# A change to a kernel

A Trainium2 kernel in raw Bass. Each change is traced through the code before it is run; then its result is given, and at the end why.

## The inputs

From the reference program:

~~~python
kernel_name = 'mk_gnn_ffn_d2_gnn_r32_7d6529'
~~~

The reference program's inputs, by name, type and shape:

~~~text
x: float32 [512, 512]
src: int32 [16384]
dst: int32 [16384]
edge_attr_16: float32 [16384, 16]
edge_weight: float32 [16384]
L0_gnn_Wq: float32 [512, 512]
L0_gnn_bq: float32 [512]
L0_gnn_Wk: float32 [512, 512]
L0_gnn_bk: float32 [512]
L0_gnn_Wv: float32 [512, 512]
L0_gnn_bv: float32 [512]
L0_gnn_Wo: float32 [512, 512]
L0_gnn_bo: float32 [512]
L0_gnn_We: float32 [16, 8]
L0_gnn_be: float32 [8]
L0_ffn_router_w: float32 [512, 8]
L0_ffn_router_b: float32 [8]
L0_ffn_gate_up_proj: float32 [8, 512, 2048]
L0_ffn_gate_up_proj_bias: float32 [8, 2048]
L0_ffn_down_proj: float32 [8, 1024, 512]
L0_ffn_down_proj_bias: float32 [8, 512]
L1_gnn_ln_gamma: float32 [512]
L1_gnn_ln_beta: float32 [512]
L1_gnn_cheb_W: float32 [5, 512, 512]
L1_gnn_cheb_b: float32 [512]
L1_gnn_lin_W: float32 [512, 512]
L1_gnn_lin_b: float32 [512]
L1_ffn_Wr: float32 [8, 512]
L1_ffn_br: float32 [8]
L1_ffn_W1: float32 [8, 512, 1024]
L1_ffn_b1: float32 [8, 1024]
L1_ffn_W2: float32 [8, 1024, 512]
L1_ffn_b2: float32 [8, 512]
~~~

## The kernel

This version passes the check below. Parts that the changes do not touch are left out, as marked.

~~~python
from contextlib import ExitStack
import concourse.bass as bass
from concourse import mybir
from concourse.alu_op_type import AluOpType as ALU
ACT = mybir.ActivationFunctionType
F32 = mybir.dt.float32
F16 = mybir.dt.float16
I32 = mybir.dt.int32
U32 = mybir.dt.uint32
AX_X = mybir.AxisListType.X
P = 128
X_SCALE = 16.0
W_SCALE = 256.0
XW_BACK = 1.0 / (X_SCALE * W_SCALE)
# ... lines 15 to 17 left out
B_SCALE = 64.0
LN_EPS = 1e-5
SHARE = 4096.0
class Chain:
    def __init__(self, eng, sem):
        self.eng, self.sem, self.base, self.k = eng, sem, 0, 0
# ... lines 24 to 26 left out
    def link(self, ins):
        self.k += 1
        ins.then_inc(self.sem, 1)
        self.eng.wait_ge(self.sem, self.base + self.k)
def build_network(nc, a, out):
    N, D = a["x"].shape
    T = N // P
    K = D // P
    C = a["src"].shape[0] // P
    H = a["be"].shape[0]
    HD = D // H
    NG = 32
    GN = N // NG
    GP = P // GN
    NE = a["router_b"].shape[0]
    J = a["chunks0"].shape[1]
    W = 64
    S = 160
    TAIL = S - P
    MORE = 2 * N // (S + 1)
    PASSES = NE + MORE
    OFF = 256
    assert D == 512 and N == 512 and T == 4 and C % 8 == 0 and GN * H == P and J == 8 and NE == 8
    ctx = ExitStack()
    with ctx:
        def sb(name, shape, dt):
            return ctx.enter_context(nc.sbuf_tensor(name, shape, dt))
        def sem(name):
            return ctx.enter_context(nc.semaphore(name))
        KB = 256
# ... lines 57 to 59 left out
        r_work = sb("r_work", [P, 28 * KB], F32)
        r_mid = sb("r_mid", [P, 16 * KB], F32)
        x_sb = sb("x_sb", [P, T, D], F32)
        r_xT = sb("r_xT", [P, 8 * KB], F32)
        r_lap = sb("r_lap", [P, 8 * KB], F32)
        diag = sb("diag", [P, T, P], F32)
        def view(region, start_kb, n, dt, pattern=None, **sizes):
            per = 2 if dt == F16 else 1
            ap = region[:, int(start_kb * KB):int(start_kb * KB) + n // per]
            if dt != F32:
                ap = ap.bitcast(dt)
            return ap.rearrange(pattern, **sizes) if pattern else ap
        xT_hi = view(r_xT, 0, K * N, F16, "p (k n) -> p k n", k=K)
        xT_lo = view(r_xT, 4, K * N, F16, "p (k n) -> p k n", k=K)
        adj = view(r_split, 40, T * N, F32, "p (t n) -> p t n", t=T)
        lap_hi = view(r_lap, 0, T * N, F16, "p (t n) -> p t n", t=T)
        lap_lo = view(r_lap, 4, T * N, F16, "p (t n) -> p t n", t=T)
# ... lines 77 to 83 stand in the diff
        qkvo_hi = [view(r_gnn, 8 * m, K * D, F16, "p (k n) -> p k n", k=K) for m in range(4)]
        qkvo_lo = [view(r_gnn, 8 * m + 4, K * D, F16, "p (k n) -> p k n", k=K) for m in range(4)]
        v_sb = view(r_mid, 0, T * D, F32, "p (t d) -> p t d", t=T)
        score = view(r_mid, 8, T * P, F32, "p (t h k) -> p t h k", t=T, h=H)
        iota_i = view(r_mid, 10, N, F32).bitcast(I32)
        eb_f = view(r_mid, 12, C * H, F32, "p (c h) -> p c h", h=H)
        dl_hot = view(r_gnn, 32, C * GN, F16, "p (c g) -> p c g", g=GN)
        eb_2 = [view(r_gnn, 4 * s, C * H * 2, F16, "p (c h two) -> p c h two", h=H, two=2) for s in range(2)]
        bv_bc = view(r_gnn, 40, D, F32)
        bo_bc = view(r_gnn, 42, D, F32)
        we_b = view(r_gnn, 44, EC * H, F32)
        be_bc = view(r_gnn, 45, H, F32)
        src_i = view(r_gnn, 46, C, F32).bitcast(I32)
        dst_i = view(r_gnn, 46.5, C, F32).bitcast(I32)
        w_f = view(r_gnn, 47, C, F32)
        src_r = view(r_mid, 8, P, F32)
        dst_r = view(r_mid, 8.5, P, F32)
        rel_r = view(r_mid, 9, P, F32)
        GC = 4
        src_hot = [view(r_work, 14 * b, GC * N, F16, "p (c n) -> p c n", c=GC) for b in range(2)]
# ... lines 104 to 111 stand in the diff
        oT_hi = [view(r_work, 16 + 2 * b, K * P, F16, "p (k n) -> p k n", k=K) for b in range(2)]
        oT_lo = [view(r_work, 17 + 2 * b, K * P, F16, "p (k n) -> p k n", k=K) for b in range(2)]
        lap_f = [view(r_gnn, 2 * t, N, F32) for t in range(T)]
        gl_b = [view(r_work, 0.625 * b, S, F32) for b in range(2)]
        ac_b = [view(r_work, 1.25 + 0.625 * b, S, F32) for b in range(2)]
        ah_b = [view(r_work, 2.5 + 0.3125 * b, S, F16) for b in range(4)]
        al_b = [view(r_work, 3.75 + 0.3125 * b, S, F16) for b in range(4)]
        yT = view(r_work, 5, K * S, F32, "p (k s) -> p k s", k=K)
        xg_hi = [view(r_work, 8 + 8 * b, K * S, F16, "p (k s) -> p k s", k=K) for b in range(2)]
        xg_lo = [view(r_work, 9.25 + 8 * b, K * S, F16, "p (k s) -> p k s", k=K) for b in range(2)]
        to_slot = view(r_work, 10.5, T * S, F16, "p (t s) -> p t s", t=T)
        y_sb = view(r_work, 12, 2 * D, F32, "p (s d) -> p s d", s=2)
        xn_hi = view(r_mid, 8, T * D, F16, "p (t d) -> p t d", t=T)
        xn_lo = view(r_mid, 12, T * D, F16, "p (t d) -> p t d", t=T)
# ... lines 126 to 133 left out
        bk = [view(r_mid, 8 * b, T * D, F32, "p (t d) -> p t d", t=T) for b in range(2)]
        bk_hi = view(r_work, 0, T * D, F16, "p (t d) -> p t d", t=T)
        bk_lo = view(r_work, 4, T * D, F16, "p (t d) -> p t d", t=T)
        xT_f = [view(r_work, 2 * k, N, F32) for k in range(K)]
        out_t = [view(r_work, 16 + 2 * t, D, F32) for t in range(T)]
        iota_n = sb("iota_n", [P, N], F16)
        ident = sb("ident", [P, P], F32)
        ones = sb("ones", [P, P], F32)
        mask = sb("mask", [P, GP], F32)
        mask2 = sb("mask2", [P, 2], F32)
        iota_e = sb("iota_e", [P, 8], F32)
        zeros = sb("zeros", [P, P], F16)
        span = sb("span", [C, 3], F32)
        base_i = view(r_lap, 3, C, F32)[0:1, :].bitcast(I32)
        flag_f = sb("flag_f", [1, 2], F32)
        flag_i = sb("flag_i", [1, 1], I32)
        src_f = view(r_lap, 0, C, F32)
        dst_f = view(r_lap, 0.5, C, F32)
        dl_h = view(r_lap, 2.5, C, F16)
        w_hi = view(r_lap, 1, C, F32)
        w_lo = view(r_lap, 1.5, C, F32)
# ... lines 155 to 160 left out
        hmax = sb("hmax", [P, T, H], F32)
        hsum = sb("hsum", [P, T, H], F32)
# ... lines 163 to 166 left out
        cols = sb("cols", [P, 4, K], F32)
        rows = [view(r_mid, 0.5 * i, P, F32) for i in range(2)]
# ... lines 169 to 175 left out
        bias = [sb(f"bias{f}", [P, PASSES, cols_of[f]], F32) for f in range(2)]
        bias_sel = [view(r_work, 24, MORE * cols_of[f] * NE, F32, "p (i c e) -> p i c e", i=MORE, c=cols_of[f])
                    for f in range(2)]
        b_out = [view(r_mid, 1 + 2 * f, D, F32)[0:NE, :] for f in range(2)]
# ... lines 180 to 218 left out
        x_dram = [nc.dram_tensor(f"x_dram{f}", [N + 1 + S, D], F32, kind="Internal").ap() for f in range(2)]
        pb = [ctx.enter_context(nc.psum_tensor(f"pb{i}", [P, 512], F32)) for i in range(8)]
# ... lines 221 to 226 left out
        base_ready = sem("base_ready")
# ... lines 228 to 237 left out
        eb_psum = sem("eb_psum")
        xt_psum = sem("xt_psum")
        xf_ready = sem("xf_ready")
        xhi_ready = sem("xhi_ready")
        xlo_ready = sem("xlo_ready")
        qw_hi = sem("qw_hi")
        qw_lo = sem("qw_lo")
        qk_psum = sem("qk_psum")
        qk_ready = sem("qk_ready")
# ... lines 247 to 255 stand in the diff
        logits_ready = sem("logits_ready")
        exp_ready = sem("exp_ready")
        prob_ready = sem("prob_ready")
        probT_psum = sem("probT_psum")
        probT_ready = sem("probT_ready")
        o_psum = sem("o_psum")
# ... lines 262 to 297 left out
        class Expert:
# ... lines 299 to 333 left out
            def hi(self, c):
                return view(r_split, 6 * (c % J), self.chunk, F16)
            def lo(self, c):
# ... lines 337 to 345 left out
        ex = [Expert(f) for f in range(2)]
        AHEAD = 4
        LAG = 3
        block = ctx.enter_context(nc.Block())
        def bc(ap, pos, n):
            shape = list(ap.shape)
            u = ap.unsqueeze(pos)
            shape.insert(pos, n)
            return u.to_broadcast(shape)
# ... lines 355 to 377 left out
        def _(sp):
            sp.dma_start(x_sb[:, :, :], a["x"].rearrange("(t p) d -> p t d", p=P)).then_inc(x_in, 16)
            for dst, name in ((src_i, "src"), (dst_i, "dst"), (w_f, "edge_weight")):
                sp.dma_start(dst, a[name].rearrange("(c p) -> c p", p=P)).then_inc(edges_in, 16)
# ... lines 382 to 430 left out
            sp.wait_ge(ex[0].y_free, last + 2)
# ... lines 432 to 434 left out
            sp.wait_ge(ex[0].whi, last * J + (J + AHEAD))
            sp.wait_ge(ex[0].wlo, last * J + (J + AHEAD))
# ... lines 437 to 449 left out
            sp.wait_ge(ex[1].y_free, last + 2)
            sp.dma_start(out, x_dram[1][1:N + 1, :]).then_inc(out_done, 16)
            sp.wait_ge(out_done, 16)
        @block.gpsimd
        def _(pool):
            nc.gpsimd.memset(ident[:, :], 0.0).then_inc(iota_step, 1)
            nc.gpsimd.memset(mask[:, :], 1.0).then_inc(iota_step, 1)
            nc.gpsimd.memset(zeros[:, :], 0.0).then_inc(tables, 1)
            nc.gpsimd.iota(iota_i, pattern=[[1, N]], base=0, channel_multiplier=0).then_inc(iota_step, 1)
# ... lines 459 to 461 left out
            nc.gpsimd.affine_select(out=mask[:, :], in_=mask[:, :], compare_op=ALU.is_ge, fill=0.0,
                                    base=0, pattern=[[-GN, GP]], channel_multiplier=1).then_inc(iota_step, 1)
            pool.wait_ge(iota_step, 4)
            nc.gpsimd.affine_select(out=mask[:, :], in_=mask[:, :], compare_op=ALU.is_ge, fill=0.0,
                                    base=GN - 1, pattern=[[GN, GP]], channel_multiplier=-1).then_inc(tables, 1)
            nc.gpsimd.tensor_copy(iota_n[:, :], iota_i).then_inc(tables, 1)
            nc.gpsimd.tensor_copy(iota_e[:, :], iota_i[:, 0:8]).then_inc(tables, 1)
            nc.gpsimd.memset(neg_half[:, :], -0.5).then_inc(tables, 1)
            nc.gpsimd.memset(ones[:, :], 1.0).then_inc(tables, 1)
# ... lines 471 to 485 left out
            nc.gpsimd.iota(spare_i[:, :], pattern=[[P, 2]], base=N + 1, channel_multiplier=1).then_inc(rank_step, 1)
# ... lines 487 to 494 left out
            def send_back(f, e):
# ... lines 496 to 510 left out
                pool.indirect_dma_start(x_dram[f], bass.IndirectOffsetOnAxis(ap=rows_i[:, e, 0:1], axis=0),
                                        y_sb[:, 0, :], None, compute_op=ALU.add).then_inc(x.y_sent, 16)
                pool.indirect_dma_start(x_dram[f], bass.IndirectOffsetOnAxis(ap=rows_i[0:TAIL, e, 1:2], axis=0),
# ... lines 514 to 516 left out
            def send_all(f):
                nc.gpsimd.memset(settled[:, f, 0:1], 0.0).then_inc(ex[f].y_free, 1)
# ... lines 519 to 521 left out
                with pool.If(n > 0):
                    for i in range(MORE):
                        with pool.If(n > i):
# ... lines 525 to 533 left out
        def _(act):
# ... lines 535 to 541 left out
            for dst, name in ((bv_bc, "bv"), (bo_bc, "bo"), (be_bc, "be"), (rt_b[0][:, :], "router_b"), (rt_b[1][:, :], "br")):
                act.dma_start(dst, a[name].partition_broadcast(P)).then_inc(small_in, 16)
# ... lines 544 to 547 left out
            def x_hi(n):
                for k in range(K):
                    act.wait_ge(xt_psum, K * n + k + 1)
                    nc.scalar.activation(xT_hi[:, k, :], pb[4 + k][:, :], ACT.Copy, scale=X_SCALE)\
                        .then_inc(xhi_ready, 1)
            def node_hi(f):
                act.wait_ge(xn_ready, T * (2 if f == 0 else 4))
                for t in range(T):
                    nc.scalar.activation(xn_hi[:, t, :], xn[:, t, :], ACT.Copy, scale=X_SCALE)\
                        .then_inc(xnhi_ready, 1)
            def weight_hi(x, e, c):
# ... lines 559 to 561 left out
                nc.scalar.activation(x.hi(c), x.stage(c), ACT.Copy, scale=W_SCALE).then_inc(x.whi, 1)
            def qkvo_hi_part(m):
                act.wait_ge(wraw_in[m], 16)
                nc.scalar.activation(qkvo_hi[m], w_raw[m].rearrange("p (k n) -> p k n", k=K), ACT.Copy,
                                     scale=W_SCALE).then_inc(qw_hi, 1)
            def qk_out(i):
                act.wait_ge(qk_psum, i + 1)
                dst, c = (qT, i) if i < K else (kT, i - K)
                nc.scalar.activation(dst[:, c, :], pb[(4 + i) % 8][:, :], ACT.Identity, bias=cols[:, i // K, c:c + 1],
                                     scale=XW_BACK).then_inc(qk_ready, 1)
# ... lines 572 to 576 left out
            for i in range(K):
                qk_out(i)
            for f in range(2):
                nc.scalar.activation(rt_hi[f][:, :, :], rt_raw[f][:, :, :], ACT.Copy, scale=W_SCALE)\
                    .then_inc(rt_split, 1)
            for i in range(K, 2 * K):
                qk_out(i)
# ... lines 584 to 589 stand in the diff
                nc.scalar.activation(adj[:, t, :], pb[t][:, :], ACT.Copy, scale=1.0 / EDGE_SCALE,
                                     accum_out=deg[:, t:t + 1]).then_inc(adj_ready, 1)
            act.wait_ge(logits_ready, 1)
            nc.scalar.activation(score, score, ACT.Exp).then_inc(exp_ready, 1)
            def prob_t(t):
                act.wait_ge(probT_psum, t + 1)
                if t >= 2:
# ... lines 597 to 602 left out
            def head_out(t):
# ... lines 604 to 606 left out
                nc.scalar.activation(oT_hi[t % 2], pb[t % 2][:, :].rearrange("p (k n) -> p k n", k=K), ACT.Copy,
                                     scale=X_SCALE).then_inc(ohi_ready, 1)
# ... lines 609 to 617 left out
            def act_hi(x, s, j, early):
# ... lines 619 to 621 left out
                nc.scalar.activation(ah_b[j % 4], ac_b[j % 2], ACT.Copy,
                                     scale=X_SCALE * XW_BACK if x.f == 0 else X_SCALE).then_inc(x.ahi, 1)
            def expert_step(x, e, j, par, first=False):
# ... lines 625 to 631 left out
                weight_hi(x, e, j + AHEAD)
                act.wait_ge(x.hid_psum, s + 1)
                if x.f == 0:
                    if not (first and j < 2):
                        act.wait_ge(x.act, s - 1)
                    nc.scalar.activation(gl_b[b], x.hid_bank(0, b), ACT.Gelu_apprx_sigmoid,
                                         bias=at_expert(bias[0], e, j), scale=XW_BACK).then_inc(x.gate, 1)
                else:
                    if not (first and j < 2):
                        act.wait_ge(x.alo, s - 1)
                    nc.scalar.activation(ac_b[b], x.hid_bank(0, b), ACT.Gelu, bias=at_expert(bias[1], e, j),
                                         scale=XW_BACK).then_inc(x.act, 1)
# ... lines 644 to 649 left out
            def turn_in(x, p):
                act.wait_ge(x.down, (p + 1) * J)
                for d in range(2):
                    nc.scalar.activation(yT[:, d, :], out_bank(d), ACT.Identity,
                                         bias=at_expert(bias[x.f], p, x.out_col + d), scale=XW_BACK / SHARE)\
                        .then_inc(x.yt_act, 1)
            def weigh(x, p):
# ... lines 657 to 659 left out
                nc.scalar.activation(y_sb[:, 0, :], pb[4][:, :], ACT.Identity, scale=at_slot(p, 0))\
# ... lines 661 to 709 left out
            for k in range(K):
                act.wait_ge(xt_psum, 2 * K + k + 1)
                nc.scalar.activation(xT_f[k], pb[4 + k][:, :], ACT.Identity, bias=cols[:, 3, k:k + 1],
                                     scale=cols[:, 2, k:k + 1]).then_inc(xf_ready, 1)
                act.wait_ge(xf_ready, k + 1)
                nc.scalar.activation(xT_hi[:, k, :], xT_f[k], ACT.Copy).then_inc(xhi_ready, 1)
            act.wait_ge(ex[0].down, last * J + J)
            for c in range(AHEAD):
                weight_hi(ex[1], 0, c)
            for i in range(4):
                for t in range(T):
# ... lines 721 to 723 left out
                    nc.scalar.activation(bk_hi[:, t, :], bk[i % 2][:, t, :], ACT.Copy,
                                         scale=B_SCALE if i < 3 else B_SCALE / 2).then_inc(bhi_ready, 1)
# ... lines 726 to 732 left out
        def _(dve):
            ch = Chain(dve, dch)
            V = nc.vector
            def layernorm(n, dst, again=False):
# ... lines 737 to 751 left out
                for t in range(T):
                    V.tensor_scalar(dst[:, t, :], x_sb[:, t, :], mv[:, t, 0:1], rstd[:, t:t + 1], ALU.subtract,
# ... lines 754 to 764 left out
            def weight_lo(x, e, c):
                dve.wait_ge(x.whi, e * J + (c + 1))
                V.scalar_tensor_tensor(x.lo(c), x.stage(c), W_SCALE, x.hi(c), ALU.mult, ALU.subtract)\
                    .then_inc(x.wlo, 1)
# ... lines 769 to 783 left out
            ch.link(V.tensor_scalar(span[:, 0:1], span[:, 0:1], float(N - W), None, ALU.min))
            V.tensor_tensor(span[:, 2:3], span[:, 1:2], span[:, 0:1], ALU.subtract)
            V.tensor_scalar(rel_r, dst_r, span[:, 0:1], None, ALU.subtract).then_inc(edge_rows, 1)
            V.tensor_scalar(before_me[:, :], iota_n[:, 0:P], slot_id[:, 0:1], None, ALU.is_gt)
            ch.link(V.tensor_reduce(mask2[:, :], mask[:, :].rearrange("p (j g) -> p g j", g=2), AX_X, ALU.add))
            ch.link(V.tensor_scalar(mask2[:, :], mask2[:, :], float(HD) ** -0.5, None, ALU.mult))
            dve.wait_ge(rows_psum, 2)
            n0, n1 = 2 * NE * J, NE * J
            V.tensor_copy(cols[:, 0:2, :], pb[2][:, n0 + n1:n0 + n1 + 2 * K].rearrange("p (v k) -> p v k", v=2))
            V.tensor_scalar(cols[:, 2:4, :], pb[2][:, n0 + n1 + 2 * K:n0 + n1 + 4 * K]
                            .rearrange("p (v k) -> p v k", v=2), X_SCALE, None, ALU.mult)
            cols0 = pb[2][:, 0:n0].rearrange("p (e j) -> p e j", e=NE)
            V.tensor_copy(bias[0][:, 0:NE, 0:J], cols0[:, :, 0:J])
            V.tensor_scalar(bias[0][:, 0:NE, J:2 * J], cols0[:, :, J:2 * J], 1.0, 1.0 / XW_BACK, ALU.add, ALU.mult)
            V.tensor_copy(bias[1][:, 0:NE, 0:J], pb[2][:, n0:n0 + n1].rearrange("p (e j) -> p e j", e=NE))
            for f in range(2):
                o = n0 + n1 + 4 * K + f * K * NE
                ins = V.tensor_scalar(bias[f][:, 0:NE, cols_of[f] - K:cols_of[f]],
                                      pb[2][:, o:o + K * NE].rearrange("p (d e) -> p e d", d=K), 1.0 / SHARE, None,
                                      ALU.mult)
            ins.then_inc(rows_read, 1)
            dve.wait_ge(edge_cols, 1)
# ... lines 806 to 811 stand in the diff
            ch.link(V.tensor_scalar(flag_f[:, 1:2], flag_f[:, 0:1], float(W), None, ALU.is_lt))
            V.tensor_copy(flag_i[:, :], flag_f[:, 1:2]).then_inc(base_ready, 1)
            qkvo_lo_part(1)
            ch.link(V.tensor_copy(w_2[0], bc(w_lo[:, :], 2, 2)))
            ch.link(V.tensor_copy(w_hi[:, :], w_2[0][:, :, 0]))
            ch.link(V.tensor_tensor(w_lo[:, :], w_lo[:, :], w_hi[:, :], ALU.subtract))
            V.tensor_copy(w_2[1], bc(w_lo[:, :], 2, 2))
            ch.link(V.tensor_copy(dst_i, dst_f[:, :]))
            ch.link(V.tensor_scalar(dst_i, dst_i, GN - 1, None, ALU.bitwise_and))
            ch.link(V.tensor_copy(dl_h[:, :], dst_i))
            qkvo_lo_part(2)
            ch.link(V.tensor_tensor(dl_hot, bc(iota_n[:, 0:GN], 1, C), bc(dl_h[:, :], 2, GN), ALU.is_equal))
# ... lines 824 to 830 left out
            ch.link(V.tensor_tensor(x_sb[:, :, :], x_sb[:, :, :], bc(bo_bc, 1, T), ALU.add))
            ch.link(V.tensor_scalar(be_bc, be_bc, EB_SCALE, None, ALU.mult))
            dve.wait_ge(eb_psum, 1)
            half = C // 2
            for i in range(2):
                ins = V.scalar_tensor_tensor(eb_f[:, half * i:half * (i + 1), :],
                                             pb[6 + i][:, :].rearrange("p (c h) -> p c h", h=H), EB_SCALE,
                                             bc(be_bc, 1, half), ALU.mult, ALU.add)
# ... lines 839 to 908 stand in the diff
            V.tensor_tensor(score, score, bc(hmax[:, :, :], 3, GN), ALU.subtract).then_inc(logits_ready, 1)
            dve.wait_ge(exp_ready, 1)
            ch.link(V.tensor_reduce(hsum[:, :, :], score, AX_X, ALU.add))
            ch.link(V.reciprocal(hsum[:, :, :], hsum[:, :, :]))
            ch.link(V.tensor_tensor(score, score, bc(hsum[:, :, :], 3, GN), ALU.mult))
            def spread(t):
                if t >= 2:
                    dve.wait_ge(probT_psum, t - 1)
                V.tensor_tensor(prob[t % 2], bc(score[:, t, :, :], 2, GP),
                                bc(bc(mask[:, :], 1, H), 3, GN), ALU.mult).then_inc(prob_ready, 1)
# ... lines 919 to 943 left out
            for t in range(T):
                V.tensor_scalar(diag[:, t, :], ident[:, :], dinv[:, t:t + 1], None, ALU.mult).then_inc(diag_ready, 1)
# ... lines 946 to 949 left out
            def choose(f):
# ... lines 951 to 964 left out
                ch.link(V.tensor_tensor(pick[:, :, :, :], bc(bc(iota_e[:, 0:NE], 1, T), 1, 2),
                                        bc(top_f[:, :, 0:2].rearrange("p t r -> p r t"), 3, NE), ALU.is_equal))
                ch.link(V.tensor_tensor(pick[:, :, :, :], pick[:, :, :, :],
                                        bc(tw[:, :, :].rearrange("p t r -> p r t"), 3, NE), ALU.mult))
# ... lines 969 to 1019 left out
            def list_biases(f):
                ch.link(V.tensor_tensor(bias_sel[f], bc(bias[f][:, 0:NE, :].rearrange("p e c -> p c e"), 1, MORE),
                                        bc(is_xe[:, :, :], 2, cols_of[f]), ALU.mult))
                V.tensor_reduce(bias[f][:, NE:PASSES, :], bias_sel[f], AX_X, ALU.add).then_inc(more_ready, 1)
# ... lines 1024 to 1056 left out
            def logits(f):
                dve.wait_ge(rt_psum, f + 1)
                V.scalar_tensor_tensor(logit[:, :, :], pb[2][:, 0:T * NE].rearrange("p (t e) -> p t e", t=T), XW_BACK,
                                       bc(rt_b[f][:, :], 1, T), ALU.mult, ALU.add).then_inc(rt_logit, 1)
# ... lines 1061 to 1193 left out
            V.tensor_tensor(logit[:, :, :], logit[:, :, :], bc(rmax[:, :], 2, NE), ALU.subtract).then_inc(rt_logit, 1)
# ... lines 1195 to 1197 left out
            ch.link(V.tensor_tensor(logit[:, :, :], logit[:, :, :], bc(rsum[:, :], 2, NE), ALU.mult))
# ... lines 1199 to 1202 left out
        def _(pe):
            MM = nc.tensor.matmul
            def mm3(o, sh, sl, mh, ml, start, stop):
                MM(o, sh, mh, start=start, stop=False)
                MM(o, sh, ml, start=False, stop=False)
                return MM(o, sl, mh, start=False, stop=stop)
# ... lines 1209 to 1220 left out
            def edges_turn():
                pe.wait_ge(edge_rows, 1)
                for n, r in enumerate((src_r, dst_r, rel_r, w_f)):
                    nc.tensor.transpose(pb[0][:, n * P:n * P + C], r, ident[:, :])
                nc.tensor.transpose(pb[1][0:1, 0:C], span[:, 0:1], ident[:, :])
                nc.tensor.transpose(pb[1][0:1, P:P + C], span[:, 2:3], ident[:, :]).then_inc(edge_cols, 1)
# ... lines 1227 to 1238 left out
            for m in range(2):
                pe.wait_ge(qw_hi, m + 1)
                pe.wait_ge(qw_lo, m + 1)
                if m == 1:
                    pe.wait_ge(rows_read, 1)
                    pe.wait_ge(base_ready, 1)
                for c in range(K):
                    for k in range(K):
                        at = slice(c * P, (c + 1) * P)
                        last = mm3(pb[4 * (1 - m) + c][:, :], qkvo_hi[m][:, k, at], qkvo_lo[m][:, k, at],
                                   xT_hi[:, k, :], xT_lo[:, k, :], k == 0, k == K - 1)
                    last.then_inc(qk_psum, 1)
                    if m == 0 and c == 1:
                        rows_turn()
                        edges_turn()
            pe.wait_ge(attr_in, 32)
            pe.wait_ge(qk_ready, K)
            for g in range(C // EC):
# ... lines 1257 to 1262 stand in the diff
                pe.wait_ge(qk_ready, K + t + 1)
                at = slice(t * P, (t + 1) * P)
                for k in range(K):
                    last = mm3(pb[t][:, :], xT_hi[:, k, at], xT_lo[:, k, at], qkvo_hi[2][:, k, :],
                               qkvo_lo[2][:, k, :], k == 0, k == K - 1)
                last.then_inc(v_psum, 1)
            pe.wait_ge(qk_ready, 2 * K)
            Q = 2 * GN
            for t in range(T):
                for i in range(P // Q):
                    at = slice(t * P + Q * i, t * P + Q * (i + 1))
                    for h in range(H):
                        r = slice(HD * (h % 2), HD * (h % 2) + HD)
# ... lines 1276 to 1296 stand in the diff
                return nc.values_load_multi_w_load_instructions(
# ... lines 1298 to 1328 stand in the diff
                if t >= 2:
                    pe.wait_ge(probT_ready, 2 * (t - 1))
                for h in range(H):
                    o = pb[(6 if t % 2 == 0 else 4) + h // 4][:, (h % 4) * P:(h % 4 + 1) * P]
                    last = nc.tensor.transpose(o, prob[t % 2][:, h, :, :].rearrange("p j k -> p (j k)"), ident[:, :])
                last.then_inc(probT_psum, 1)
            def attend(t):
# ... lines 1336 to 1341 left out
                for h in range(H):
                    o = pb[t % 2][HD * (h % 2):HD * (h % 2) + HD, (h // 2) * P:(h // 2 + 1) * P]
                    last = MM(o, v_sb[:, t, h * HD:(h + 1) * HD], probT[t % 2][:, h, :], start=True, stop=True)
# ... lines 1345 to 1363 left out
            for t in range(T):
                pe.wait_ge(diag_ready, t + 1)
                MM(pb[3][:, t * P:(t + 1) * P], ones[:, :], diag[:, t, :], start=True, stop=True)\
                    .then_inc(dinv_psum, 1)
            def route(f):
                pe.wait_ge(rt_split_lo, 2)
                for t in range(T):
                    at = slice(t * P, (t + 1) * P)
                    for k in range(K):
                        last = mm3(pb[2][:, t * NE:(t + 1) * NE], xT_hi[:, k, at], xT_lo[:, k, at], rt_hi[f][:, k, :],
                                   rt_lo[f][:, k, :], k == 0, k == K - 1)
                last.then_inc(rt_psum, 1)
            def positions(f):
                pe.wait_ge(comb_ready, f + 1)
                for t in range(T):
                    o = pb[2][:, (2 * T + t) * NE:(2 * T + t + 1) * NE]
                    MM(o, before_me[:, :], chosen[:, t, :], start=True, stop=t == 0)
                    for s in range(t):
                        MM(o, ones_h[:, :], chosen[:, s, :], start=False, stop=s == t - 1)
                for t in range(T):
                    last = MM(pb[2][:, 3 * T * NE:(3 * T + 1) * NE], ones_h[:, :], chosen[:, t, :], start=t == 0,
                              stop=t == T - 1)
                last.then_inc(place_psum, 1)
            def slot_rows(x, e):
                pe.wait_ge(x.aux_ready, e + 1)
                for s in range(2):
                    at = slice(P * s, min(P * s + P, S))
                    for t in range(T):
                        for part in range(2):
                            last = MM(slot_bank(s), to_slot[:, t, at], aux[:, t, part, :], start=t + part == 0,
# ... lines 1394 to 1496 left out
            def through(m, bank, stop):
                pe.wait_ge(cheb_hi, K * (CHEB_ORDER.index(m) + 1))
                pe.wait_ge(cheb_lo, K * (CHEB_ORDER.index(m) + 1))
                for t in range(T):
                    at = slice(t * P, (t + 1) * P)
# ... lines 1502 to 1506 left out
            def propagate(i, bank):
# ... lines 1508 to 1510 left out
                for t in range(T):
                    at = slice(t * P, (t + 1) * P)
# ... lines 1513 to 1516 left out
            for k in range(K):
                pe.wait_ge(xhi_ready, 2 * K + k + 1)
                pe.wait_ge(xlo_ready, 2 * K + k + 1)
                for t in range(T):
                    at = slice(t * P, (t + 1) * P)
# ... lines 1522 to 1545 left out
    E, J, P = 8, 8, 128
# ... lines 1547 to 1581 left out
~~~

## The check

Each version is built for the chip and then run in the instruction-level simulator with its race detector on. The run must end, and the outputs must be finite and agree with the reference within bounds. A version can fail by a data race, a semaphore race, a deadlock, NaN or inf, wrong values, a read of memory that it has not written, or a refusal by the build. The simulator fills memory that was never written with NaN and refuses most reads of bytes that still belong to an earlier tile.

## Change 1, to the kernel above

~~~diff
--- before.py
+++ after.py
@@ -77,7 +77,7 @@
         EC = P // 16
         attr = view(r_work, 0, C // EC * P, F32, "p (g e) -> p g e", e=P)
         xn = view(r_work, 16, T * D, F32, "p (t d) -> p t d", t=T)
-        score_m = [view(r_work, 8 + b, T * H // 2 * GN, F32, "p (t h k) -> p t h k", t=T, h=H // 2) for b in range(2)]
+        score_m = [view(r_mid, 12 + b, T * H // 2 * GN, F32, "p (t h k) -> p t h k", t=T, h=H // 2) for b in range(2)]
         w_raw = [view(r_split, 8 * m, K * D, F32) for m in range(4)]
         qT = view(r_split, 32, K * N, F32, "p (k n) -> p k n", k=K)
         kT = view(r_split, 40, K * N, F32, "p (k n) -> p k n", k=K)
@@ -104,8 +104,15 @@
         dst_hi = [view(r_work, 14 * b + 4, GC * N, F16, "p (c n) -> p c n", c=GC) for b in range(2)]
         dst_lo = [view(r_work, 14 * b + 8, GC * N, F16, "p (c n) -> p c n", c=GC) for b in range(2)]
         ebd = [view(r_work, 14 * b + 12, GC * 2 * P, F16, "p (c s q) -> p c s q", c=GC, s=2) for b in range(2)]
+        src_off = diag[:, :, :].rearrange("p t q -> p (t q)").bitcast(F16).rearrange("p (i n) -> p i n", i=2)
+        src_neg = view(r_lap, 3.5, C, F32)
         rel_2 = view(r_lap, 5.5, 2 * C, F16, "p (c two) -> p c two", two=2)
         w_2 = [view(r_lap, 6 + 0.5 * s, 2 * C, F16, "p (c two) -> p c two", two=2) for s in range(2)]
+        NB = 4
+        src_hot_n = [view(r_work, 7 * b, GC * N, F16, "p (c n) -> p c n", c=GC) for b in range(NB)]
+        dst_n = [[view(r_work, 7 * b + 4 + 0.5 * s, GC * W, F16, "p (c n) -> p c n", c=GC) for s in range(2)]
+                 for b in range(NB)]
+        ebd_n = [view(r_work, 7 * b + 5, GC * 2 * P, F16, "p (c s q) -> p c s q", c=GC, s=2) for b in range(NB)]
         rel_hot = [view(r_lap, 4.5 + 0.5 * b, GC * W, F16, "p (c w) -> p c w", c=GC) for b in range(2)]
         prob = [view(r_work, 4 * b, H * P, F32, "p (h j k) -> p h j k", h=H, j=GP) for b in range(2)]
         probT = [view(r_work, 8 + 4 * b, H * P, F32, "p (h q) -> p h q", h=H) for b in range(2)]
@@ -247,9 +254,12 @@
         v_psum = sem("v_psum")
         v_ready = sem("v_ready")
         score_psum = sem("score_psum")
+        score_far = sem("score_far")
         score_read = sem("score_read")
         hot_ready = sem("hot_ready")
         hot_used = sem("hot_used")
+        off_ready = sem("off_ready")
+        hot_act = sem("hot_act")
         rel_ready = sem("rel_ready")
         scatter_psum = sem("scatter_psum")
         adj_ready = sem("adj_ready")
@@ -584,6 +594,31 @@
             act.wait_ge(qw_lo, 4)
             for c in range(AHEAD):
                 weight_hi(ex[0], 0, c)
+            def source(b, one, hot, n):
+                nc.scalar.activation(src_off[:, b % 2, :], iota_n[:, :], ACT.Abs, bias=src_neg[:, one])\
+                    .then_inc(off_ready, 1)
+                act.wait_ge(off_ready, n)
+                nc.scalar.activation(hot, src_off[:, b % 2, :], ACT.Relu, bias=ones[:, 0:1], scale=-1.0)\
+                    .then_inc(hot_act, 1)
+            def sources(i, b, bufs, hot, free):
+                if free:
+                    act.wait_ge(hot_used, i * bufs + (b - bufs + 1))
+                if free or b >= 2:
+                    act.wait_ge(hot_act, i * bufs + (b - 1))
+                source(b, bass.ds(i * (bufs * GC) + b * GC, 1), hot[b][:, 0, :], i * bufs + (b + 1))
+            def all_sources(bufs, hot):
+                for b in range(bufs):
+                    sources(0, b, bufs, hot, False)
+                with act.Fori(1, C // (bufs * GC)) as i:
+                    for b in range(bufs):
+                        sources(i, b, bufs, hot, True)
+            act.wait_ge(base_ready, 1)
+            act.wait_ge(eb_psum, 1)
+            narrow = act.value_load(flag_i[0:1, 0:1], min_val=0, max_val=1)
+            with act.If(narrow):
+                all_sources(NB, src_hot_n)
+            with act.Else():
+                all_sources(2, src_hot)
             act.wait_ge(scatter_psum, 1)
             act.wait_ge(score_psum, T)
             for t in range(T):
@@ -806,6 +841,7 @@
             V.tensor_copy(src_f[:, :], pb[0][:, 0:C])
             V.tensor_copy(dst_f[:, :], pb[0][:, P:P + C])
             V.tensor_copy(rel_2, bc(pb[0][:, 2 * P:2 * P + C], 2, 2))
+            V.tensor_scalar(src_neg[:, :], pb[0][:, 0:C], -1.0, None, ALU.mult)
             ch.link(V.tensor_scalar(w_lo[:, :], pb[0][:, 3 * P:3 * P + C], EDGE_SCALE, None, ALU.mult))
             V.tensor_copy(base_i[:, :], pb[1][0:1, 0:C])
             ch.link(V.tensor_reduce(flag_f[:, 0:1], pb[1][0:1, P:P + C], AX_X, ALU.max))
@@ -839,70 +875,95 @@
                 (ch.add if i == 0 else ch.link)(ins)
             ch.link(V.tensor_copy(eb_2[0], bc(eb_f, 3, 2)))
             ch.link(V.tensor_tensor(eb_2[1], bc(eb_f, 3, 2), eb_2[0], ALU.subtract))
-            for t in range(T):
+            def values(t):
                 dve.wait_ge(v_psum, t + 1)
                 V.scalar_tensor_tensor(v_sb[:, t, :], pb[t][:, :], XW_BACK, bv_bc, ALU.mult, ALU.add)\
                     .then_inc(v_ready, 1)
-            dve.wait_ge(score_psum, T)
-            for i in range(2):
-                both = pb[4 + i][:, :].rearrange("p (t h g k) -> p t h g k", t=T, h=H // 2, g=2)
-                ch.link(V.tensor_scalar(score_m[i].rearrange("p t h k -> p (t h) k"),
-                                        both[:, :, :, 1, :].rearrange("p t h k -> p (t h) k"), mask2[:, 1:2], None,
-                                        ALU.mult))
-                for t in range(T):
-                    V.scalar_tensor_tensor(score[:, t, i:H:2, :], both[:, t, :, 0, :],
-                                           mask2[:, 0:1], score_m[i][:, t, :, :], ALU.mult, ALU.add)                        .then_inc(score_read, 1)
+            def take_scores():
+                dve.wait_ge(score_psum, T)
+                for i in range(2):
+                    both = pb[4 + i][:, :].rearrange("p (t h g k) -> p t h g k", t=T, h=H // 2, g=2)
+                    V.tensor_scalar(score_m[i].rearrange("p t h k -> p (t h) k"),
+                                    both[:, :, :, 1, :].rearrange("p t h k -> p (t h) k"), mask2[:, 1:2], None,
+                                    ALU.mult).then_inc(score_far, 1)
+                    dve.wait_ge(score_far, i + 1)
+                    for t in range(T):
+                        V.scalar_tensor_tensor(score[:, t, i:H:2, :], both[:, t, :, 0, :], mask2[:, 0:1],
+                                               score_m[i][:, t, :, :], ALU.mult, ALU.add).then_inc(score_read, 1)
             def pairs(ap):
                 return ap.rearrange("p c (m two) -> p c m two", two=2)
-            def one_hots(i, b, free, windowed):
+            def targets(b, at, hot, ebd_b, windowed):
+                for c in range(1, GC):
+                    V.tensor_scalar(hot[:, c, :], iota_n[:, :], src_f[:, at(c, 1)], None, ALU.is_equal)
+                for s in range(2):
+                    last = V.tensor_tensor(ebd_b[:, :, s, :].rearrange("p c (h m two) -> p c h m two", h=H, two=2),
+                                           bc(pairs(dl_hot[:, at(0, GC), :]), 2, H),
+                                           bc(eb_2[s][:, at(0, GC), :, :], 3, GN // 2), ALU.mult)
+                return last
+            def near_hots(i, b, free):
+                def at(c, n):
+                    return bass.ds(i * (NB * GC) + (b * GC + c), n)
+                if free:
+                    dve.wait_ge(hot_used, i * NB + (b - NB + 1))
+                V.tensor_tensor(pairs(rel_hot[b % 2]),
+                                bc(iota_n[:, 0:W].rearrange("p (m two) -> p m two", two=2), 1, GC),
+                                bc(rel_2[:, at(0, GC), :], 2, W // 2), ALU.is_equal).then_inc(rel_ready, 1)
+                targets(b, at, src_hot_n[b], ebd_n[b], True)
+                dve.wait_ge(rel_ready, i * NB + (b + 1))
+                for s in range(2):
+                    last = V.tensor_tensor(pairs(dst_n[b][s]), pairs(rel_hot[b % 2]),
+                                           bc(w_2[s][:, at(0, GC), :], 2, W // 2), ALU.mult)
+                last.then_inc(hot_ready, 1)
+            def far_hots(i, b, free):
+                def at(c, n):
+                    return bass.ds(i * (2 * GC) + (b * GC + c), n)
                 if free:
                     dve.wait_ge(hot_used, i * 2 + (b - 1))
-                at = bass.ds(i * (2 * GC) + b * GC, GC)
-                if windowed:
-                    V.tensor_tensor(pairs(rel_hot[b]), bc(iota_n[:, 0:W].rearrange("p (m two) -> p m two", two=2), 1, GC),
-                                    bc(rel_2[:, at, :], 2, W // 2), ALU.is_equal).then_inc(rel_ready, 1)
                 for c in range(GC):
-                    one = bass.ds(i * (2 * GC) + (b * GC + c), 1)
-                    V.tensor_scalar(src_hot[b][:, c, :], iota_n[:, :], src_f[:, one], None, ALU.is_equal)
-                if windowed:
-                    dve.wait_ge(rel_ready, i * 2 + (b + 1))
-                    for dst, w in ((dst_hi, w_2[0]), (dst_lo, w_2[1])):
-                        V.tensor_tensor(pairs(dst[b][:, :, 0:W]), pairs(rel_hot[b]), bc(w[:, at, :], 2, W // 2), ALU.mult)
-                else:
-                    for c in range(GC):
-                        one = bass.ds(i * (2 * GC) + (b * GC + c), 1)
-                        for dst, w in ((dst_hi, w_hi), (dst_lo, w_lo)):
-                            V.tensor_scalar(dst[b][:, c, :], iota_n[:, :], dst_f[:, one], w[:, one], ALU.is_equal,
-                                            ALU.mult)
-                for s in range(2):
-                    last = V.tensor_tensor(ebd[b][:, :, s, :].rearrange("p c (h m two) -> p c h m two", h=H, two=2),
-                                           bc(pairs(dl_hot[:, at, :]), 2, H), bc(eb_2[s][:, at, :, :], 3, GN // 2),
-                                           ALU.mult)
-                last.then_inc(hot_ready, 1)
-            def all_one_hots(windowed):
-                rounds = C // (2 * GC) // AHEAD
+                    for dst, w in ((dst_hi, w_hi), (dst_lo, w_lo)):
+                        V.tensor_scalar(dst[b][:, c, :], iota_n[:, :], dst_f[:, at(c, 1)], w[:, at(c, 1)], ALU.is_equal,
+                                        ALU.mult)
+                targets(b, at, src_hot[b], ebd[b], False).then_inc(hot_ready, 1)
+            def all_near():
+                near_hots(0, 0, False)
+                values(0)
+                values(1)
+                near_hots(0, 1, False)
+                values(2)
+                values(3)
+                near_hots(0, 2, False)
+                take_scores()
+                near_hots(0, 3, False)
+                rounds = C // (NB * GC)
                 for c in range(AHEAD):
-                    if c == 0:
-                        one_hots(0, 0, False, windowed)
-                        one_hots(0, 1, False, windowed)
-                    with dve.Fori(max(1, rounds * c), rounds * (c + 1)) as i:
-                        one_hots(i, 0, True, windowed)
-                        one_hots(i, 1, True, windowed)
+                    with dve.Fori(max(1, rounds // AHEAD * c), rounds // AHEAD * (c + 1)) as i:
+                        for b in range(NB):
+                            near_hots(i, b, True)
                     weight_lo(ex[0], 0, c)
-            dve.wait_ge(score_read, 2 * T)
+            def all_far():
+                for t in range(T):
+                    values(t)
+                take_scores()
+                far_hots(0, 0, False)
+                far_hots(0, 1, False)
+                with dve.Fori(1, C // (2 * GC)) as i:
+                    for b in range(2):
+                        far_hots(i, b, True)
+                for c in range(AHEAD):
+                    weight_lo(ex[0], 0, c)
             dve.wait_ge(base_ready, 1)
             narrow = dve.value_load(flag_i[0:1, 0:1], min_val=0, max_val=1)
             with dve.If(narrow):
-                all_one_hots(True)
+                all_near()
             with dve.Else():
-                all_one_hots(False)
+                all_far()
             dve.wait_ge(scatter_psum, 1)
             flat = score.rearrange("p t h k -> p t (h k)")
             for s in range(2):
                 for i in range(2):
                     ins = V.scalar_tensor_tensor(
                         flat[:, 2 * i:2 * i + 2, :],
-                        pb[4 + i][:, :].rearrange("p (t s q) -> p t s q", t=2, s=2)[:, :, s, :],
+                        pb[6 + i][:, :].rearrange("p (t s q) -> p t s q", t=2, s=2)[:, :, s, :],
                         1.0 / EB_SCALE, flat[:, 2 * i:2 * i + 2, :], ALU.mult, ALU.add)
                     ch.link(ins)
             ch.link(V.tensor_reduce(hmax[:, :, :], score, AX_X, ALU.max))
@@ -1257,6 +1318,7 @@
                 last = MM(pb[6 + g // 8][:, (g % 8) * EC * H:(g % 8 + 1) * EC * H], attr[:, g, :], we_b,
                           start=True, stop=True)
             last.then_inc(eb_psum, 1)
+            narrow = pe.value_load(flag_i[0:1, 0:1], min_val=0, max_val=1)
             pe.wait_ge(qw_hi, 3)
             pe.wait_ge(qw_lo, 3)
             for t in range(T):
@@ -1276,21 +1338,22 @@
                         o = pb[4 + h % 2][Q * i:Q * (i + 1), P * t + Q * (h // 2):P * t + Q * (h // 2 + 1)]
                         last = MM(o, qT[r, h // 2, at], kT[r, h // 2, at], start=True, stop=True)
                 last.then_inc(score_psum, 1)
-            def scatter(i, b, windowed, firsts, after=None):
-                pe.wait_ge(hot_ready, i * 2 + (b + 1))
+            def scatter(i, b, bufs, c0, hot, hi, lo, ebd_b, firsts=None, after=None):
+                pe.wait_ge(hot_ready, i * bufs + (b + 1))
+                pe.wait_ge(hot_act, i * bufs + (b + 1))
                 for c in range(GC):
-                    if windowed:
-                        cols, n = bass.ds(firsts[b * GC + c], W), W
+                    if firsts:
+                        cols, n = bass.ds(firsts[c0 + c], W), W
                     else:
                         cols, n = slice(0, N), N
                     if c == 1 and after:
                         after()
                     for t in range(T):
-                        w = src_hot[b][:, c, t * P:(t + 1) * P]
-                        MM(pb[t][:, cols], w, dst_hi[b][:, c, 0:n], start=False, stop=False, skip_group_check=True)
-                        MM(pb[t][:, cols], w, dst_lo[b][:, c, 0:n], start=False, stop=False, skip_group_check=True)
-                        last = MM(pb[4 + t // 2][:, 256 * (t % 2):256 * (t % 2) + 256], w,
-                                  ebd[b][:, c, :, :].rearrange("p s q -> p (s q)"), start=False, stop=False,
+                        w = hot[:, c, t * P:(t + 1) * P]
+                        MM(pb[t][:, cols], w, hi[:, c, 0:n], start=False, stop=False, skip_group_check=True)
+                        MM(pb[t][:, cols], w, lo[:, c, 0:n], start=False, stop=False, skip_group_check=True)
+                        last = MM(pb[6 + t // 2][:, 256 * (t % 2):256 * (t % 2) + 256], w,
+                                  ebd_b[:, c, :, :].rearrange("p s q -> p (s q)"), start=False, stop=False,
                                   skip_group_check=True)
                 last.then_inc(hot_used, 1)
             def window_starts(o):
@@ -1298,31 +1361,32 @@
                     base_i[0:1, bass.ds(o, 2 * GC)], engines=[mybir.EngineType.PE], min_val=0,
                     max_val=N - W, skip_runtime_bounds_check_because="a minimum with N - W made them")[1]
             def narrow_scatter():
-                turns = 4
+                turns = 8
                 with pe.Fori(0, C // (2 * GC * turns)) as i:
                     firsts = window_starts(i * (2 * GC * turns))
                     for r in range(turns):
                         coming = []
                         def load_next():
                             coming.extend(window_starts(i * (2 * GC * turns) + (r + 1) * 2 * GC))
-                        scatter(i * turns + r, 0, True, firsts)
-                        scatter(i * turns + r, 1, True, firsts, load_next if r < turns - 1 else None)
+                        for h in range(2):
+                            b = (2 * r + h) % NB
+                            scatter(i, 2 * r + h, 2 * turns, h * GC, src_hot_n[b], dst_n[b][0], dst_n[b][1], ebd_n[b],
+                                    firsts, load_next if h == 1 and r < turns - 1 else None)
                         firsts = coming
             def wide_scatter():
                 with pe.Fori(0, C // (2 * GC)) as i:
                     for b in range(2):
-                        scatter(i, b, False, None)
+                        scatter(i, b, 2, 0, src_hot[b], dst_hi[b], dst_lo[b], ebd[b])
             pe.wait_ge(v_ready, T)
-            pe.wait_ge(score_read, 2 * T)
-            for t in range(T + 2):
-                MM(pb[t][:, :], zeros[:, :], iota_n[:, :], start=True, stop=False, skip_group_check=True)
-            narrow = pe.value_load(flag_i[0:1, 0:1], min_val=0, max_val=1)
+            totals = [pb[t] for t in range(T)] + [pb[6], pb[7]]
+            for o in totals:
+                MM(o[:, :], zeros[:, :], iota_n[:, :], start=True, stop=False, skip_group_check=True)
             with pe.If(narrow):
                 narrow_scatter()
             with pe.Else():
                 wide_scatter()
-            for t in range(T + 2):
-                last = MM(pb[t][:, :], zeros[:, :], iota_n[:, :], start=False, stop=True, skip_group_check=True)
+            for o in totals:
+                last = MM(o[:, 0:1], zeros[:, :], iota_n[:, 0:1], start=False, stop=True, skip_group_check=True)
             last.then_inc(scatter_psum, 1)
             def transpose_prob(t):
                 pe.wait_ge(prob_ready, t + 1)
~~~

### Trace

1. The diff, in order.
 - `score_m` moves from `r_work` 8..10 to `r_mid` 12..14.
 - New views: `src_off` over `diag`, `src_neg` at `r_lap` 3.5, and four-deep `src_hot_n`, `dst_n`, `ebd_n` in `r_work`.
 - New semaphores: `score_far`, `off_ready`, `hot_act`.
 - ACT builds the c = 0 source one-hot of each block, by Abs then Relu.
 - DVE writes `src_neg` and splits its one-hot code into near and far paths. Value and score reads move inside the branches, and its `score_read` wait goes.
 - The logit read moves from `pb[4+i]` to `pb[6+i]`.
 - PE loads `narrow` earlier, adds a `hot_act` wait, uses 8 turns, puts totals in `pb[0..3]`, `pb[6]`, `pb[7]`, drops its `score_read` wait, and closes with one-column matmuls.

2. Sizes. `GN * H == P` with GN = 512/32 = 16 gives H = 8. `pb[6 + i][:, :].rearrange("p (c h) -> p c h", h=H)` with half = C//2 gives C = 128. `score_m` is 4·4·16 = 256 floats, 1 KB each. `eb_f` is 1024 floats, at `r_mid` 12..16, so the two overlap. The last reader of `eb_f` is `ch.link(V.tensor_tensor(eb_2[1], ...))`, whose link makes DVE wait before any `take_scores`. `score` (8..10) and `iota_i` (10..12) are disjoint from it.

3. `r_work` slots. `src_hot_n[b]` is 4 KB at 7b, the `dst_n` pair fills 7b+4..7b+5, and `ebd_n` fills 7b+5..7b+7. Four slots end at exactly 28, the region's size. The first fills are earlier than before: are `attr` (0..8) and `xn` (16..24) dead? `attr` is read by the matmuls ending in `last.then_inc(eb_psum, 1)`. Both DVE and ACT wait on `eb_psum` before writing. The transposes of `xn` precede those matmuls on PE, and the Trainium skill's TensorE page says MATMULs complete in program order. Both are dead.

4. `src_neg` is 128 floats, `r_lap` 3.5..4. `base_i` ends at 3.5 and `rel_hot` starts at 4.5. Views on lines 155 to 160 are not shown. It is written from `pb[0]` before the `base_ready` increment, and ACT waits on `base_ready` before reading it. PE rewrites `pb[0]` in the m = 1 projection only after `pe.wait_ge(base_ready, 1)`. `src_off` is 1024 F16 over the 512 floats of `diag`. `diag` is filled on DVE in a later stage, from `dinv`, and by then `scatter_psum`, which follows every `hot_act` wait, has been passed.

5. ACT arithmetic. `ACT.Abs` with bias −src gives |n − src|, at most 511 and exact in F16. Relu(1 − that) is 1 at n = src and 0 elsewhere. Is the Abs result visible to Relu? `act.wait_ge(off_ready, n)` with n = i·bufs+b+1 forces it. Both functions are named by the Trainium skill's ScalarE page as filler in every table set. The bias operands are [P,1] SBUF columns, and the dynamic one has the form already used through `at_expert`. `iota_n` and `ones` come from Pool. DVE has used `iota_n` in `before_me` before `base_ready`. The wait covering `ones` is in omitted lines and cannot be closed here.

6. ACT counts, narrow. Round 0: b = 0 and 1 run freely. b = 2 waits `hot_act` ≥ 1, so `src_off[0]` has been consumed; b = 3 waits ≥ 2. Round 1, b = 0: `hot_used` ≥ 1 and `hot_act` ≥ 3. Round 7, b = 3: `hot_used` ≥ 28 (block 27, same slot) and `hot_act` ≥ 30. The total is 32. Wide: round 1, b = 0 waits `hot_used` ≥ 1; round 15, b = 1 waits ≥ 30. The total is again 32.

7. DVE counts, near. `rounds` is 8, so the four loops cover 1; 2..3; 4..5; 6..7, after the hand-written round 0. With 4 blocks a round that is 32 `hot_ready`. PE runs i = 0..1 over 16 blocks: the first wait is 1, a middle one (i = 1, r = 0, h = 0) is 17, the last is 32. Slot (2r+h)%4 equals the block number mod 4. Window starts load at 64i + 8(r+1), 8 at a time, indexed `c0 + c` from 0..7. At i = 1, r = 7 the range is 120..127, so it stays in bounds.

8. `rel_hot` still has two buffers, while the first four blocks no longer wait for `hot_used`. Can block 2 overwrite `rel_hot[0]` under block 0's products? Block 1 has already executed `dve.wait_ge(rel_ready, 2)`. That increment comes from an instruction behind block 0's products on the FIFO VectorE queue. Block 3 is covered by the wait for 3, and later blocks follow the same pattern.

9. Producers of one slot: ACT writes c = 0 and DVE writes c = 1..3, so their bytes are disjoint. PE waits for both `hot_ready` and `hot_act` before reading. Refills wait on `hot_used`, attached to the last matmul of the block.

10. PSUM. Before PE zeroes `pb[6]` and `pb[7]`, have DVE's `eb_f` reads finished? PE waits `pe.wait_ge(v_ready, T)`, and those increments follow the linked `eb_2` operations. The same wait covers `values` reading `pb[0..3]`. `take_scores` reads `pb[4]` and `pb[5]`, which scatter no longer writes, so no bank is shared while the engines overlap. `transpose_prob` writes them only after `prob_ready`, far later on DVE.

11. Removed `score_read` waits: is `score` settled before the logit addition? `near_hots(0, 3)` or `far_hots(0, 0)` follows `take_scores` on DVE and increments `hot_ready`. PE needs that increment before `scatter_psum`, and DVE waits on `scatter_psum`. Inside `take_scores`, `dve.wait_ge(score_far, i + 1)` orders `score_m` before its use. Values and scores are each taken once in either branch.

12. Deadlock. Before blocking on `score_psum`, DVE needs only PE's value and score matmuls, which precede `pe.wait_ge(v_ready, T)`. ACT has passed every `qk_out` by then, so `qk_ready` is full. ACT's `eb_psum` needs only `qk_ready` K and inputs. `weight_lo` needs `whi` up to 4, issued by ACT before `all_sources`. No cycle appears.

13. Closing matmuls: `o[:, 0:1]` adds zero to one column. Do the other columns miss anything? `zeros` contributes nothing, and the Trainium skill's PSUM page says `last_mm` has no observable effect. The opening start=True matmul wrote all 512 columns, so later adds accumulate. `scatter_psum` stays on the final matmul, and the logits are read from `pb[6+i]`, matching `pb[6 + t // 2]`.

14. PE's early `value_load` follows the `base_ready` wait in the m = 1 projection. With eight unrolled turns, at most sixteen starts are live at once, as with four. How registers are released is not shown, so a register shortage at build is a residual risk.

15. No fault is established. The riskiest new access is the double-buffered `rel_hot` under four-deep slots, closed by `dve.wait_ge(rel_ready, i * NB + (b + 1))`. What remains uncertain is the unseen wait covering `ones` and the registers of the longer unroll. The forecast is a pass.

Verdict before the run: it passes the check (chance of passing: 78 in 100).

### Result

The version passed the check. It also gave the right result on a Trainium2 chip.

## Why change 1 passed

A near version deadlocked:

~~~text
DeadlockException: Deadlock detected!
simulate(): machine quiescent with 63 timeline(s) still parked — deadlock:
  core 0 I-10148: parked on SemWait { wait: SyncWait { sync_type: semaphore, id: 142, ant_name: Some("prob_ready"), wait_mode: sem_ge_imm, wait_value: Some(1), wait_reg: None }, receive_overhead_ns: 29 }
  core 0 I-106
~~~

From that version to this one:

~~~diff
--- before.py
+++ after.py
@@ -255,4 +255,5 @@
         v_ready = sem("v_ready")
         score_psum = sem("score_psum")
+        score_far = sem("score_far")
         score_read = sem("score_read")
         hot_ready = sem("hot_ready")
@@ -883,7 +884,8 @@
                 for i in range(2):
                     both = pb[4 + i][:, :].rearrange("p (t h g k) -> p t h g k", t=T, h=H // 2, g=2)
-                    ch.link(V.tensor_scalar(score_m[i].rearrange("p t h k -> p (t h) k"),
-                                            both[:, :, :, 1, :].rearrange("p t h k -> p (t h) k"), mask2[:, 1:2], None,
-                                            ALU.mult))
+                    V.tensor_scalar(score_m[i].rearrange("p t h k -> p (t h) k"),
+                                    both[:, :, :, 1, :].rearrange("p t h k -> p (t h) k"), mask2[:, 1:2], None,
+                                    ALU.mult).then_inc(score_far, 1)
+                    dve.wait_ge(score_far, i + 1)
                     for t in range(T):
                         V.scalar_tensor_tensor(score[:, t, i:H:2, :], both[:, t, :, 0, :], mask2[:, 0:1],
~~~

The risk is in the counting. `Chain.link` counts while the program is built: `self.k += 1`, then `wait_ge(self.sem, self.base + self.k)`. The change puts `take_scores()` in both `all_near()` and `all_far()`, so its two score multiplies are emitted twice, but only one branch runs.

With `ch.link` around them, as in the near version, `k` grows by four while `dch` rises by two. On the narrow path the first link after the branches, `ch.link(ins)` in the logit sum, then waits for a value two too high. DVE stops there and `prob_ready` is never incremented.

The message fits: a timeline is parked on `prob_ready` at `wait_value: Some(1)`, the first wait of `transpose_prob`. On the wide path the links inside `all_far()` would already stall, before any `hot_ready`, and PE would likely stop earlier; so the narrow branch likely ran. The DVE wait itself is not in the part of the message that is printed.

Here `.then_inc(score_far, 1)` with `dve.wait_ge(score_far, i + 1)` counts 1 and 2 from zero in whichever branch runs and leaves the chain alone. The wait is still needed, because `score_m` is read next on the same engine; the Trainium skill says DVE's drain does not make that safe. The rule about the count comes from the code.

The trace in hindsight. The forecast was right. Step 11 quotes the deciding wait, `dve.wait_ge(score_far, i + 1)`, but only as ordering `score_m` before its use. Step 12 finds no cycle without testing the build-time count of `Chain` across the two branches, which is what the near version got wrong. The remark in step 11 that scores are taken once in either branch was the place to ask it.

Two doubts rested on left-out lines or on unknown builder behaviour: the wait covering `ones` in step 5 and the registers in step 14. The pass settles both for this build and the path that ran. The inputs are not printed, so which path the check's run took is not shown, and the other path counts as not run.

To carry over. When code that waits through a counter kept at build time is moved into both sides of a runtime branch, compare the increments emitted with those one path executes, and check the first wait after the branch against the smaller number.
